# A change to a kernel

A Trainium2 kernel in raw Bass. Each change is traced through the code before it is run; then its result is given, and at the end why.

## The inputs

From the reference program:

~~~python
kernel_name = 'mk_adj_ffn_d1_adj_r2_86e5a4'
~~~

The reference program's inputs, by name, type and shape:

~~~text
x: float32 [512, 128]
adj: int32 [512, 512]
L0_gnn_h_neigh: float32 [512, 128]
L0_gnn_Wq: float32 [128, 128]
L0_gnn_bq: float32 [128]
L0_gnn_Wk: float32 [128, 128]
L0_gnn_bk: float32 [128]
L0_gnn_Wv: float32 [128, 128]
L0_gnn_bv: float32 [128]
L0_gnn_Wo: float32 [128, 128]
L0_gnn_bo: float32 [128]
L0_gnn_E: float32 [2, 128]
L0_ffn_Wr: float32 [128, 8]
L0_ffn_br: float32 [8]
L0_ffn_ln_g: float32 [8, 128]
L0_ffn_ln_b: float32 [8, 128]
L0_ffn_W1: float32 [8, 128, 512]
L0_ffn_b1: float32 [8, 512]
L0_ffn_W2: float32 [8, 512, 128]
L0_ffn_b2: float32 [8, 128]
~~~

## The kernel

This version passes the check below. Parts that the changes do not touch are left out, as marked.

~~~python
from contextlib import ExitStack
import concourse.bass as bass
from concourse import mybir
ALU = mybir.AluOpType
ACT = mybir.ActivationFunctionType
F32 = mybir.dt.float32
F32R = mybir.dt.float32r
BF16 = mybir.dt.bfloat16
I32 = mybir.dt.int32
U32 = mybir.dt.uint32
P = 128
EPS = 1e-5
MASKED = -1e9
LOWEST_MAX = -1e8
TINY = 1e-30
HEAD_ROWS = 32
PARTS = 2
def gnn_ffn_kernel(nc, x, adj, h_neigh, Wq, bq, Wk, bk, Wv, bv, Wo, bo, E, Wr, br, ln_g, ln_b, W1, b1, W2, b2, out):
    T, D = x.shape
    N = h_neigh.shape[0]
    NE, _, F = W1.shape
    NT, NI, FC = T // P, N // P, F // P
    DH = 16
    H = D // DH
    G = 4
    NG = H // G
    HT = 2
    NHALF = NT // HT
    TOK = HT * P
    NU = NHALF * NG
    KROWS = 96
    MAXROW = 4 * DH
    assert D == P and N == 512 and T == 512 and H == 8
    NS_U = HT * G
    NIP = NI // 2
    NX_U = NIP * G
    LEAD = NS_U + 6
    NP_RING = 2 * G
    NXE_RING = 3
    NH_RING = 8
    HALF_E = NE * FC
    C_E1, C_BK, C_BQ, NEARLY = 0, 1, 2, 3
    C_B1, C_G, C_B = NEARLY, NEARLY + NE * FC, NEARLY + NE * FC + NE
    NROWS = NE * FC + 2 * NE
    with ExitStack() as ctx:
        def sb(name, shape, dt):
            return ctx.enter_context(nc.sbuf_tensor(name, shape, dt))
        def sem(name):
            return ctx.enter_context(nc.semaphore(name))
        bank = [ctx.enter_context(nc.psum_tensor(f"bank{i}", [P, 512], F32)) for i in range(8)]
        S_BANK, X_BANK, O_BANK, MISC = [0, 1], [2, 3, 4], [5, 6], 7
        x_sb = sb("x_sb", [P, NT, D], F32)
        adj_sb = sb("adj_sb", [P, NT, N], I32)
        hn_sb = sb("hn_sb", [P, NI, D], F32)
        w_sb = sb("w_sb", [P, 3, D], F32)
        wo_sb = sb("wo_sb", [P, D], F32)
        rows_early = sb("rows_early", [NEARLY, D], F32)
        rows = sb("rows", [NROWS, D], F32)
        bv_bc = sb("bv_bc", [P, D], F32)
        bo_bc = sb("bo_bc", [P, D], F32)
# ... lines 61 to 65 left out
        ident = sb("ident", [P, P], F32)
        identb = sb("identb", [P, P], BF16)
        pick_q = sb("pick_q", [P, PARTS, H, MAXROW], F32R)
        pick_k = sb("pick_k", [P, PARTS, H, MAXROW], F32R)
        half_pow = sb("half_pow", [P, NT], F32)
        euler = sb("euler", [P, HT], F32)
        expert_no = sb("expert_no", [P, NE], F32)
        stats = sb("stats", [P, NT, 6], F32)
# ... lines 74 to 79 left out
        wT = sb("wT", [P, 4, D], F32)
        cols = sb("cols", [P, NEARLY + NROWS], F32)
        msgT = sb("msgT", [P, N], F32)
        q_full = sb("q_full", [P, T], F32)
        q_part = sb("q_part", [P, PARTS, T], F32R)
        k_part = sb("k_part", [P, PARTS, N], F32R)
        QA = sb("QA", [KROWS, H, T], F32R)
        KA = sb("KA", [KROWS, H, N], F32R)
        Va = sb("Va", [P, NI, H, HEAD_ROWS], F32)
        maskb = sb("maskb", [P, NT, N], BF16)
# ... lines 90 to 95 left out
        PT = sb("PT", [P, NP_RING, 512], F32)
# ... lines 97 to 124 left out
        k_full = xe[:, 0:N // TOK, :].rearrange("p a n -> p (a n)")
        xe_part = sb("xe_part", [P, NXE_RING, PARTS, TOK], F32R)
        hid = PT[:, :, 0:TOK]
        acc = sb("acc", [P, 2, NT, D], F32)
        in_hn, in_w, in_wo, in_rows, in_bc, in_adj = (sem(n) for n in ("in_hn", "in_w", "in_wo", "in_rows", "in_bc", "in_adj"))
        in_x = [sem(f"in_x_{half}") for half in range(NHALF)]
        in_early, cols_early_ready, early_done = sem("in_early"), sem("cols_early_ready"), sem("early_done")
        in_adj2, in_bc2 = sem("in_adj2"), sem("in_bc2")
        in_small, in_w1, in_w2 = sem("in_small"), [sem(f"in_w1_{e}") for e in range(NE)], [sem(f"in_w2_{e}") for e in range(NE)]
        ident_ready, pick_zero, pick_ready, const_ready, pool_step = sem("ident_ready"), sem("pick_zero"), sem("pick_ready"), sem("const_ready"), sem("pool_step")
        dve_step, act_step = sem("dve_step"), sem("act_step")
        var1_ready, rstd1_ready, xn1_ready, xn1T_ready = sem("var1_ready"), sem("rstd1_ready"), sem("xn1_ready"), sem("xn1T_ready")
        xT_done, w_done, hT_done, rows_done, wo_done, q_done, k_done, v_done, mT_done = (
            sem(n) for n in ("xT_done", "w_done", "hT_done", "rows_done", "wo_done", "q_done", "k_done", "v_done", "mT_done"))
        wT_ready, cols_ready, msgT_ready, kfull_ready, qpart_ready, kpart_ready = (
            sem(n) for n in ("wT_ready", "cols_ready", "msgT_ready", "kfull_ready", "qpart_ready", "kpart_ready"))
        va_ready, maskb_ready, maskT_ready, woT_ready, xb_ready = (
            sem(n) for n in ("va_ready", "maskb_ready", "maskT_ready", "woT_ready", "xb_ready"))
        maskb2_ready = sem("maskb2_ready")
# ... lines 144 to 155 left out
            sem(n) for n in ("w1hi_ready", "w1part_ready", "xe_ready", "f1_done", "hid_ready", "f2_done", "y_used", "stored"))
        block = ctx.enter_context(nc.Block())
        unit = [(half, g) for half in range(NHALF) for g in range(NG)]
        picks = [(what, pair) for g in range(NG) for what in (0, 1) for pair in (2 * g, 2 * g + 1)]
        picks += [(2, pair) for pair in range(H // 2)]
        PICK_BANK = [4, 6, 3]
        def tile_of(r):
            return r // 2 % HT, 2 * (r // (2 * HT)) + r % 2
        @block.sync
        def _(sp):
            sp.dma_start(x_sb[:, 0:HT, :], x[0:TOK, :].rearrange("(t p) d -> p t d", p=P)).then_inc(in_x[0], 16)
            sp.dma_start(rows_early[C_E1:C_E1 + 1, :], E[1:2, :]).then_inc(in_early, 16)
            sp.dma_start(w_sb[:, 1, :], Wk).then_inc(in_w, 16)
            sp.dma_start(w_sb[:, 0, :], Wq).then_inc(in_w, 16)
            sp.dma_start(adj_sb[:, 0:HT, :], adj[0:TOK, :].rearrange("(t p) n -> p t n", p=P)).then_inc(in_adj, 16)
            sp.dma_start(x_sb[:, HT:NT, :], x[TOK:T, :].rearrange("(t p) d -> p t d", p=P)).then_inc(in_x[1], 16)
            sp.dma_start(adj_sb[:, HT:NT, :], adj[TOK:T, :].rearrange("(t p) n -> p t n", p=P)).then_inc(in_adj2, 16)
            sp.dma_start(wo_sb[:], Wo).then_inc(in_wo, 16)
            for e in range(NE):
                sp.dma_start(w1_sb[:, e, :], W1[e]).then_inc(in_w1[e], 16)
            for u, (half, g) in enumerate(unit):
                sp.wait_ge(nmaxT_ready, u + 1)
                sp.dma_start(QA[MAXROW:MAXROW + PARTS, G * g:G * g + G, half * TOK:(half + 1) * TOK].bitcast(F32),
                             nmaxT[:, u, :]).then_inc(nmax_in, 16)
                if u < NE // 2:
                    for e in (2 * u, 2 * u + 1):
                        sp.dma_start(w2_sb[:, e, :, :], W2[e].rearrange("(c p) d -> p c d", p=P)).then_inc(in_w2[e], 16)
            for half in range(NHALF):
                sp.wait_ge(y_used, NE * (half + 1))
                sp.dma_start(out[half * TOK:(half + 1) * TOK, :].rearrange("(t p) d -> p t d", p=P),
                             acc[:, (NE - 1) % 2, half * HT:(half + 1) * HT, :]).then_inc(stored, 16)
            sp.wait_ge(stored, 16 * NHALF)
        @block.gpsimd
        def _(pool):
            steps = [0]
            def step(ins):
                steps[0] += 1
                ins.then_inc(pool_step, 1)
                pool.wait_ge(pool_step, steps[0])
            step(pool.memset(ident[:], 0.0))
            pool.affine_select(out=ident[:], in_=ident[:], compare_op=ALU.not_equal, fill=1.0, base=0,
                               pattern=[[-1, P]], channel_multiplier=1).then_inc(ident_ready, 1)
            pool.memset(half_pow[:], -0.5)
            pool.memset(euler[:], 2.718281828459045)
            step(pool.memset(identb[:], 0.0))
            pool.affine_select(out=identb[:], in_=identb[:], compare_op=ALU.not_equal, fill=1.0, base=0,
                               pattern=[[-1, P]], channel_multiplier=1).then_inc(ident_ready, 1)
            for half in range(NHALF):
                pool.wait_ge(var1_ready, half + 1)
                pool.tensor_tensor(rstd[:, half * HT:(half + 1) * HT], var_eps[:, half * HT:(half + 1) * HT],
                                   half_pow[:, 0:HT], ALU.pow).then_inc(rstd1_ready, 1)
                pool.wait_ge(rstd1_ready, half + 1)
                pool.memset((KA, QA)[half][MAXROW:KROWS, :, :].bitcast(F32), (1.0, 0.0)[half]).then_inc(const_ready, 1)
                pool.wait_ge(const_ready, half + 1)
            pool.dma_start(bv_bc[:], bv.partition_broadcast(P)).then_inc(in_bc, 16)
            pool.memset(Va[:], 0.0).then_inc(const_ready, 1)
            pool.wait_ge(const_ready, 3)
            pool.memset(Va[:, :, :, DH:DH + 1], 1.0).then_inc(const_ready, 1)
            pool.wait_ge(const_ready, 4)
            pool.dma_start(rows[0:NE * FC, :], b1.rearrange("e (c p) -> (e c) p", p=P)).then_inc(in_rows, 16)
            pool.dma_start(rows[NE * FC:NE * FC + NE, :], ln_g).then_inc(in_rows, 16)
            pool.dma_start(rows[NE * FC + NE:NROWS, :], ln_b).then_inc(in_rows, 16)
            pool.dma_start(bo_bc[:], bo.partition_broadcast(P)).then_inc(in_bc2, 16)
            pool.dma_start(br_bc[:], br.partition_broadcast(P)).then_inc(in_bc2, 16)
            pool.dma_start(wr_sb[:], Wr).then_inc(in_small, 16)
            pool.dma_start(b2_sb[:], b2).then_inc(in_small, 16)
            pool.wait_ge(in_adj2, 16)
            for t in range(HT, NT):
                pool.tensor_scalar(maskb[:, t, :], adj_sb[:, t, :], 0.0, MASKED, ALU.is_equal, ALU.mult).then_inc(maskb2_ready, 1)
            pool.iota(expert_no[:], pattern=[[1, NE]], base=0, channel_multiplier=0,
                      allow_small_or_imprecise_dtypes=True).then_inc(const_ready, 1)
            pool.wait_ge(in_bc2, 32)
            for t in range(NT):
                last = pool.tensor_tensor(xb[:, t, :], x_sb[:, t, :], bo_bc[:], ALU.add)
            last.then_inc(xb_ready, 1)
            def w1_rest(e):
                pool.wait_ge(w1hi_ready, e + 1)
                pool.tensor_tensor(w1_part[:, e, 1, :], w1_sb[:, e, :], w1_part[:, e, 0, :].bitcast(F32),
                                   ALU.subtract).then_inc(w1part_ready, 1)
            for e in range(NE // 2):
                w1_rest(e)
            for half in range(NHALF):
                ts = slice(half * HT, (half + 1) * HT)
                pool.wait_ge(vw_ready, half + 1)
                pool.tensor_tensor(rvw[:, ts, :].rearrange("p t k -> p (t k)"), vw[:, ts, :].rearrange("p t k -> p (t k)"),
                                   half_pow[:], ALU.pow).then_inc(rvw_ready, 1)
                pool.wait_ge(gap_ready, half + 1)
                pool.tensor_tensor(egap[:, ts], euler[:], gap[:, ts], ALU.pow).then_inc(egap_ready, 1)
                if half == 0:
                    for e in range(NE // 2, NE):
                        w1_rest(e)
        @block.tensor
        def _(pe):
            misc_uses = [(cols_early_ready, 1)]
            pe.wait_ge(ident_ready, 1)
            pe.wait_ge(in_hn, 16)
            for i in range(NI):
                last = pe.transpose(bank[2][:, i * P:(i + 1) * P], hn_sb[:, i, :], ident[:])
            last.then_inc(hT_done, 1)
            pe.wait_ge(in_early, 16 * NEARLY)
            pe.transpose(bank[MISC][:, 0:NEARLY], rows_early[:], ident[0:NEARLY, 0:NEARLY]).then_inc(early_done, 1)
            pe.wait_ge(in_w, 48)
            for k in range(3):
                last = pe.transpose(bank[1][:, k * P:(k + 1) * P], w_sb[:, k, :], ident[:])
            last.then_inc(w_done, 1)
            def transpose_xn1(half):
                pe.wait_ge(xn1_ready, half + 1)
                if half == 1:
                    pe.wait_ge(msgT_ready, 1)
                for k in range(HT):
                    last = pe.transpose(bank[(0, 2)[half]][:, k * P:(k + 1) * P], xn1[:, half * HT + k, :], ident[:])
                last.then_inc(xT_done, 1)
            def project_q(half):
                pe.wait_ge(xn1T_ready, half + 1)
                b = bank[(3, 2)[half]][:, half * TOK:(half + 1) * TOK]
                pe.matmul(b, wT[:, 0, :], xn1T[:, half * TOK:(half + 1) * TOK], start=True, stop=True).then_inc(q_done, 1)
            def project_v():
                for i in range(NI):
                    last = pe.matmul(bank[5][:, i * P:(i + 1) * P], msgT[:, i * P:(i + 1) * P], wT[:, 2, :], start=True, stop=True)
                last.then_inc(v_done, 1)
            transpose_xn1(0)
            pe.wait_ge(wT_ready, 1)
            pe.wait_ge(msgT_ready, 1)
            pe.matmul(bank[4][:], wT[:, 1, :], msgT[:], start=True, stop=True).then_inc(k_done, 1)
            project_q(0)
            def pick(n):
                what, pair = picks[n]
                half = max(what - 1, 0)
                at = slice(0, N) if what == 0 else slice(half * TOK, (half + 1) * TOK)
                src, pick_w = (k_part, pick_k) if what == 0 else (q_part, pick_q)
                if what == 0:
                    pe.wait_ge(kpart_ready, 1)
                else:
                    pe.wait_ge(qpart_ready, half + 1)
                pe.wait_ge(pick_ready, 2 * PARTS)
                if n >= len(PICK_BANK):
                    pe.wait_ge(heads_ready, 2 * (n - len(PICK_BANK) + 1))
                b = bank[PICK_BANK[n % len(PICK_BANK)]]
                for part in range(PARTS):
                    last = pe.matmul(b[:, at], pick_w[:, part, 2 * pair:2 * pair + 2, :].rearrange("p a r -> p (a r)"),
                                     src[:, part, at], start=(part == 0), stop=(part == PARTS - 1))
                last.then_inc(picked, 1)
            def score(n):
                u, r = n // NS_U, n % NS_U
                half, g = unit[u]
                t, j = tile_of(r)
                t += half * HT
                if t % HT == 0:
                    pe.wait_ge(heads_ready, 2 * picks.index((1 + half, (G * g + j) // 2)) + 1 + j % 2)
                if n >= 2:
                    pe.wait_ge(s_used, n - 1)
                pe.matmul(bank[S_BANK[n % 2]][:], QA[:, G * g + j, t * P:(t + 1) * P], KA[:, G * g + j, :],
                          start=True, stop=True).then_inc(s_done, 1)
            def transpose_maxima(u):
                pe.wait_ge(nmax_ready, u + 1)
                misc_free()
                for t in range(HT):
                    last = pe.transpose(bank[MISC][0:PARTS * G, t * P:(t + 1) * P],
                                        nmax_part[:, u, t, :, :].bitcast(F32).rearrange("p a b -> p (a b)"), ident[:])
                last.then_inc(nmaxT_done, 1)
                misc_uses.append((nmaxT_ready, u + 1))
            def misc_free():
                if misc_uses:
                    pe.wait_ge(*misc_uses[-1])
# ... lines 320 to 353 left out
            def transpose_output(u):
                pe.wait_ge(o_ready, u + 1)
                misc_free()
                for t in range(HT):
                    last = pe.transpose(bank[MISC][:, t * P:(t + 1) * P], O_sb[:, u, t * P:(t + 1) * P], ident[:])
                last.then_inc(oT_done, 1)
                misc_uses.append((onat_ready, u + 1))
            def transpose_normalised(half):
                misc_free()
                for t in range(HT):
                    last = pe.transpose(bank[MISC][:, t * P:(t + 1) * P],
                                        o_nat[:, half, t, :, :].rearrange("p h d -> p (h d)"), ident[:])
                last.then_inc(onatT_done, 1)
                misc_uses.append((onatT_ready, half + 1))
            def project(half):
                misc_free()
                for t in range(HT):
                    last = pe.matmul(bank[MISC][:, t * P:(t + 1) * P], o_natT[:, half, t * P:(t + 1) * P], wT[:, 3, :],
                                     start=True, stop=True)
                last.then_inc(proj_done, 1)
                misc_uses.append((x2_ready, half + 1))
            def transpose_xn2(half):
                pe.wait_ge(xn2_ready, half + 1)
                misc_free()
                for t in range(HT):
                    last = pe.transpose(bank[MISC][:, t * P:(t + 1) * P], xn2[:, half * HT + t, :], ident[:])
                last.then_inc(xn2T_done, 1)
                misc_uses.append((xn2T_ready, half + 1))
            def route(half):
                pe.wait_ge(in_small, 32)
                misc_free()
                for t in range(HT):
                    last = pe.matmul(bank[MISC][:, t * NE:(t + 1) * NE], xn2T[:, half, t * P:(t + 1) * P], wr_sb[:],
                                     start=True, stop=True)
                last.then_inc(logits_done, 1)
                misc_uses.append((logits_used, half + 1))
            def transpose_weights(half):
                pe.wait_ge(wexp_ready, half + 1)
                misc_free()
                for t in range(HT):
                    last = pe.transpose(bank[MISC][0:NE, t * P:(t + 1) * P], wexp[:, half * HT + t, :], ident[:])
                last.then_inc(wexpT_done, 1)
                misc_uses.append((wexpT_ready, half + 1))
            def output_bias(half):
                misc_free()
                for t in range(HT):
                    last = pe.matmul(bank[MISC][:, t * P:(t + 1) * P], wexpT[:, half, t * P:(t + 1) * P], b2_sb[:],
                                     start=True, stop=True)
                last.then_inc(b2_done, 1)
                misc_uses.append((acc0_ready, half + 1))
# ... lines 404 to 431 left out
            def transpose_masks(half):
                pe.wait_ge(ident_ready, 2)
                if half == 0:
                    pe.wait_ge(maskb_ready, HT)
                else:
                    pe.wait_ge(maskb2_ready, HT)
                misc_free()
                b = bank[MISC][:].bitcast(BF16)
                for i in range(NI):
                    for k in range(HT):
                        last = pe.transpose(b[:, i * TOK + k * P:i * TOK + (k + 1) * P],
                                            maskb[:, half * HT + k, i * P:(i + 1) * P], identb[:])
                last.then_inc(mT_done, 1)
                misc_uses.append((maskT_ready, half + 1))
            pick(0)
            pick(1)
            pick(2)
            pe.wait_ge(const_ready, 2)
            for n in range(G):
                score(n)
            pick(3)
            project_v()
            for n in range(G, NS_U):
                score(n)
                pick(n)
            transpose_xn1(1)
            transpose_masks(0)
            project_q(1)
            pe.wait_ge(in_rows, 16 * 3)
            pe.wait_ge(in_wo, 16)
            misc_free()
            pe.transpose(bank[MISC][:, 0:NROWS], rows[:], ident[0:NROWS, 0:NROWS])
            pe.transpose(bank[MISC][:, P:2 * P], wo_sb[:], ident[:]).then_inc(rows_done, 1)
            misc_uses.append((woT_ready, 1))
            for n in range(NS_U, NS_U + 2):
# ... lines 467 to 497 left out
        def _(act):
            steps = [0]
            act.dma_start(hn_sb[:], h_neigh.rearrange("(i p) d -> p i d", p=P)).then_inc(in_hn, 16)
            act.dma_start(rows_early[C_BK:C_BK + 1, :], bk.rearrange("(a d) -> a d", a=1)).then_inc(in_early, 16)
            act.dma_start(rows_early[C_BQ:C_BQ + 1, :], bq.rearrange("(a d) -> a d", a=1)).then_inc(in_early, 16)
            act.dma_start(w_sb[:, 2, :], Wv).then_inc(in_w, 16)
            act.wait_ge(early_done, 1)
            act.activation(cols[:, 0:NEARLY], bank[MISC][:, 0:NEARLY], ACT.Copy).then_inc(cols_early_ready, 1)
            act.wait_ge(cols_early_ready, 1)
            act.wait_ge(hT_done, 1)
            act.activation(msgT[:], bank[2][:], ACT.Identity, bias=cols[:, C_E1:C_E1 + 1]).then_inc(msgT_ready, 1)
            act.wait_ge(w_done, 1)
            act.activation(wT[:, 0:3, :].rearrange("p a d -> p (a d)"), bank[1][:, 0:3 * P], ACT.Copy).then_inc(wT_ready, 1)
            act.wait_ge(k_done, 1)
            act.activation(k_full[:], bank[4][:], ACT.Identity, bias=cols[:, C_BK:C_BK + 1]).then_inc(kfull_ready, 1)
            def heads(n):
                what, pair = picks[n]
                at = slice(0, N) if what == 0 else slice((what - 1) * TOK, what * TOK)
                act.wait_ge(picked, n + 1)
                for a in range(2):
                    act.activation((QA if what else KA)[0:MAXROW, 2 * pair + a, at],
                                   bank[PICK_BANK[n % len(PICK_BANK)]][64 * a:64 * (a + 1), at], ACT.Copy).then_inc(heads_ready, 1)
            for n in range(H):
                heads(n)
            act.wait_ge(xT_done, 2)
            act.activation(xn1T[:, TOK:T], bank[2][:, 0:TOK], ACT.Copy).then_inc(xn1T_ready, 1)
            def masks(half):
                act.wait_ge(mT_done, half + 1)
                act.activation(maskT[:, :, half * TOK:(half + 1) * TOK], bank[MISC][:].bitcast(BF16).rearrange("p (i t) -> p i t", i=NI),
                               ACT.Copy).then_inc(maskT_ready, 1)
# ... lines 528 to 532 left out
            def maxima(u):
                act.wait_ge(nmaxT_done, u + 1)
                act.activation(nmaxT[:, u, :], bank[MISC][0:PARTS * G, 0:TOK], ACT.Copy).then_inc(nmaxT_ready, 1)
            def exponential(n):
                act.wait_ge(st_done, n + 1)
                if n >= NP_RING:
                    act.wait_ge(pv_done, n // G - 1)
                act.activation(PT[:, n % NP_RING, :], bank[X_BANK[n % len(X_BANK)]][:], ACT.Exp).then_inc(exp_done, 1)
            def output(u):
                act.wait_ge(pv_done, NIP * (u + 1))
                act.activation(O_sb[:, u, :], bank[O_BANK[u % 2]][:, 0:TOK], ACT.Copy).then_inc(o_ready, 1)
            def w1_rounded(e):
                act.wait_ge(in_w1[e], 16)
                act.activation(w1_part[:, e, 0, :], w1_sb[:, e, :], ACT.Copy).then_inc(w1hi_ready, 1)
            def from_misc(done, dst, ready, half, rows_=P):
                act.wait_ge(done, half + 1)
                act.activation(dst, bank[MISC][0:rows_, 0:TOK], ACT.Copy).then_inc(ready, 1)
# ... lines 550 to 583 left out
        def _(dve):
            steps = [0]
            def step(ins):
                steps[0] += 1
                ins.then_inc(dve_step, 1)
                dve.wait_ge(dve_step, steps[0])
            def first_norm(half):
                ts = range(half * HT, (half + 1) * HT)
                dve.wait_ge(in_x[half], 16)
                for t in ts:
                    last = dve.bn_stats(stats[:, t, :], x_sb[:, t, :])
                step(last)
                for t in ts:
                    last = dve.bn_aggr(mv[:, t, :], stats[:, t, :])
                step(last)
                dve.tensor_scalar(var_eps[:, half * HT:(half + 1) * HT], mv[:, half * HT:(half + 1) * HT, 1], EPS, None,
                                  ALU.add).then_inc(var1_ready, 1)
            def first_norm_b(half):
                dve.wait_ge(rstd1_ready, half + 1)
                for t in range(half * HT, (half + 1) * HT):
                    last = dve.tensor_scalar(xn1[:, t, :], x_sb[:, t, :], mv[:, t, 0:1], rstd[:, t:t + 1], ALU.subtract, ALU.mult)
                last.then_inc(xn1_ready, 1)
            def queries(half):
                at = slice(half * TOK, (half + 1) * TOK)
                dve.wait_ge(q_done, half + 1)
                step(dve.tensor_scalar(q_full[:, at], bank[(3, 2)[half]][:, at], cols[:, C_BQ:C_BQ + 1], float(DH) ** -0.5,
                                       ALU.add, ALU.mult))
                step(dve.tensor_copy(q_part[:, 0, at], q_full[:, at]))
                dve.tensor_tensor(q_part[:, 1, at], q_full[:, at], q_part[:, 0, at].bitcast(F32), ALU.subtract).then_inc(qpart_ready, 1)
            dve.memset(pick_q[:].bitcast(F32), 0.0).then_inc(pick_zero, 1)
            dve.memset(pick_k[:].bitcast(F32), 0.0).then_inc(pick_zero, 1)
            first_norm(0)
            dve.wait_ge(pick_zero, 2)
            dve.wait_ge(ident_ready, 1)
            head_rows = ident[:].rearrange("p (h d) -> p h d", d=DH).unsqueeze(2).broadcast_to([P, H, 2, DH])
            for part in range(PARTS):
                q_cols = pick_q[:, part, :, :].rearrange("p h (c r d) -> p h c r d", c=2, d=DH)[:, :, part, :, :]
                k_cols = pick_k[:, part, :, :].rearrange("p h (r c d) -> p h r c d", c=2, d=DH)[:, :, :, part, :]
                dve.tensor_copy(q_cols, head_rows).then_inc(pick_ready, 1)
                dve.tensor_copy(k_cols, head_rows).then_inc(pick_ready, 1)
            first_norm_b(0)
            dve.wait_ge(xT_done, 1)
            dve.tensor_copy(xn1T[:, 0:TOK], bank[0][:, 0:TOK]).then_inc(xn1T_ready, 1)
            first_norm(1)
            dve.wait_ge(kfull_ready, 1)
            step(dve.tensor_copy(k_part[:, 0, :], k_full[:]))
            dve.tensor_tensor(k_part[:, 1, :], k_full[:], k_part[:, 0, :].bitcast(F32), ALU.subtract).then_inc(kpart_ready, 1)
            dve.wait_ge(cols_early_ready, 1)
            queries(0)
            dve.wait_ge(in_adj, 16)
            for t in range(HT):
                dve.tensor_scalar(maskb[:, t, :], adj_sb[:, t, :], 0.0, MASKED, ALU.is_equal, ALU.mult).then_inc(maskb_ready, 1)
            first_norm_b(1)
            def values():
                dve.wait_ge(v_done, 1)
                dve.wait_ge(in_bc, 16)
                dve.wait_ge(const_ready, 4)
                for i in range(NI):
                    last = dve.tensor_tensor(Va[:, i, :, 0:DH], bank[5][:, i * P:(i + 1) * P].rearrange("p (h d) -> p h d", d=DH),
                                             bv_bc[:].rearrange("p (h d) -> p h d", d=DH), ALU.add)
                last.then_inc(va_ready, 1)
            def maximum(n):
                u, r = n // NS_U, n % NS_U
                t, j = tile_of(r)
                if n == 0:
                    dve.wait_ge(maskb_ready, HT)
                if n == NG * NS_U:
                    dve.wait_ge(maskb2_ready, HT)
                dve.wait_ge(s_done, n + 1)
                dve.tensor_tensor_reduce(out=junk[:, n % 2, :], in0=bank[S_BANK[n % 2]][:],
                                         in1=maskb[:, unit[u][0] * HT + t, :], scale=1.0, scalar=-3e38,
                                         op0=ALU.add, op1=ALU.max, accum_out=mx[:, u, t * G + j:t * G + j + 1]).then_inc(s_used, 1)
            def negative_maxima(u):
                dve.wait_ge(s_used, NS_U * (u + 1))
                nm = nmax[:, u, :].rearrange("p (t j) -> p t j", j=G)
                step(dve.tensor_scalar(nmax[:, u, :], mx[:, u, :], LOWEST_MAX, -1.0, ALU.max, ALU.mult))
                step(dve.tensor_copy(nmax_part[:, u, :, 0, :], nm))
                dve.tensor_tensor(nmax_part[:, u, :, 1, :], nm, nmax_part[:, u, :, 0, :].bitcast(F32),
                                  ALU.subtract).then_inc(nmax_ready, 1)
            def normalise(u):
                half, g = unit[u]
                dve.wait_ge(oT_done, u + 1)
                o = bank[MISC][:, 0:TOK].rearrange("p (t j r) -> p t j r", t=HT, j=G)
                d = den[:, u, :].rearrange("p (t j) -> p t j", j=G)
                step(dve.tensor_scalar(d, o[:, :, :, DH], TINY, None, ALU.max))
                step(dve.reciprocal(rden[:, u, :], den[:, u, :]))
                for t in range(HT):
                    r = rden[:, u, t * G:(t + 1) * G].unsqueeze(2).broadcast_to([P, G, DH])
                    last = dve.tensor_tensor(o_nat[:, half, t, G * g:G * g + G, :], o[:, t, :, 0:DH], r, ALU.mult)
                last.then_inc(onat_ready, 1)
# ... lines 674 to 688 left out
            def second_norms_b(half):
                ts = slice(half * HT, (half + 1) * HT)
                dve.wait_ge(rvw_ready, half + 1)
                for t in range(half * HT, (half + 1) * HT):
                    last = dve.tensor_scalar(xn2[:, t, :], x2[:, t, :], mv2[:, t, 0:1], rvw[:, t, 1:2], ALU.subtract, ALU.mult)
                last.then_inc(xn2_ready, 1)
                step(dve.tensor_tensor(sw[:, ts], vw[:, ts, 1], rvw[:, ts, 1], ALU.mult))
                step(dve.tensor_tensor(sdb[:, ts], sw[:, ts], rvw[:, ts, 0], ALU.mult))
# ... lines 697 to 714 left out
            def router_b(half):
                ts, tiles = slice(half * HT, (half + 1) * HT), range(half * HT, (half + 1) * HT)
                dve.wait_ge(egap_ready, half + 1)
                step(dve.tensor_scalar(dgap[:, ts], egap[:, ts], 1.0, None, ALU.add))
                step(dve.reciprocal(wtop[:, ts, 0], dgap[:, ts]))
                step(dve.tensor_tensor(wtop[:, ts, 1], wtop[:, ts, 0], egap[:, ts], ALU.mult))
                dve.wait_ge(const_ready, 5)
                for t in tiles:
                    dve.tensor_scalar(wfirst[:, t, :], expert_no[:], top_no[:, t, 0:1], wtop[:, t, 0:1], ALU.is_equal, ALU.mult)
                    last = dve.tensor_scalar(wsecond[:, t, :], expert_no[:], top_no[:, t, 1:2], wtop[:, t, 1:2], ALU.is_equal, ALU.mult)
                step(last)
                dve.tensor_tensor(wexp[:, ts, :], wfirst[:, ts, :], wsecond[:, ts, :], ALU.add).then_inc(wexp_ready, 1)
            def start_sum(half):
                ts = slice(half * HT, (half + 1) * HT)
                dve.wait_ge(b2_done, half + 1)
                dve.tensor_tensor(acc[:, 1, ts, :], bank[MISC][:, 0:TOK].rearrange("p (t d) -> p t d", d=D), x2[:, ts, :],
                                  ALU.add).then_inc(acc0_ready, 1)
                dve.wait_ge(acc0_ready, half + 1)
            def expert_in(m):
                half, e = m // NE, m % NE
                if e == 0:
                    dve.wait_ge(cols_ready, 1)
                    dve.wait_ge(xn2T_ready, half + 1)
                if m >= NXE_RING:
                    dve.wait_ge(f1_done, FC * (m - NXE_RING + 1))
                z = m % NXE_RING
                step(dve.tensor_scalar(xe[:, z, :], xn2T[:, half, :], cols[:, C_G + e:C_G + e + 1], cols[:, C_B + e:C_B + e + 1],
                                       ALU.mult, ALU.add))
                step(dve.tensor_copy(xe_part[:, z, 0, :], xe[:, z, :]))
                dve.tensor_tensor(xe_part[:, z, 1, :], xe[:, z, :], xe_part[:, z, 0, :].bitcast(F32), ALU.subtract).then_inc(xe_ready, 1)
            def add_expert(m):
                half, e = m // NE, m % NE
                if e == 0:
                    dve.wait_ge(wexp_ready, half + 1)
                dve.wait_ge(f2_done, FC * (m + 1))
                for k in range(HT):
                    t = half * HT + k
                    last = dve.scalar_tensor_tensor(out=acc[:, e % 2, t, :], in0=bank[S_BANK[m % 2]][:, k * P:(k + 1) * P],
                                                    scalar=wexp[:, t, e:e + 1], in1=acc[:, 1 - e % 2, t, :],
                                                    op0=ALU.mult, op1=ALU.add)
                last.then_inc(y_used, 1)
                dve.wait_ge(y_used, m + 1)
# ... lines 757 to 791 left out
_INS = ['x', 'adj', 'L0_gnn_h_neigh', 'L0_gnn_Wq', 'L0_gnn_bq', 'L0_gnn_Wk', 'L0_gnn_bk', 'L0_gnn_Wv', 'L0_gnn_bv',
        'L0_gnn_Wo', 'L0_gnn_bo', 'L0_gnn_E', 'L0_ffn_Wr', 'L0_ffn_br', 'L0_ffn_ln_g', 'L0_ffn_ln_b', 'L0_ffn_W1',
        'L0_ffn_b1', 'L0_ffn_W2', 'L0_ffn_b2']
_OUTS = [((512, 128), 'float32')]
def kernel(**inputs):
# ... lines 797 to 802 left out
    for name in _INS:
        a = _np.ascontiguousarray(inputs[name])
        arrays[f"in_{name}_dram"] = a
        args.append(nc.dram_tensor(f"in_{name}_dram", a.shape, _mybir.dt.from_np(a.dtype), kind="ExternalInput").ap())
    for i, (shape, dtype) in enumerate(_OUTS):
        dt = _mybir.dt.from_np(_np.dtype(dtype))
        args.append(nc.dram_tensor(f"out_{i}_dram", shape, dt, kind="ExternalOutput").ap())
# ... lines 810 to 814 left out
~~~

## The check

Each version is built for the chip and then run in the instruction-level simulator with its race detector on. The run must end, and the outputs must be finite and agree with the reference within bounds. A version can fail by a data race, a semaphore race, a deadlock, NaN or inf, wrong values, a read of memory that it has not written, or a refusal by the build. The simulator fills memory that was never written with NaN and refuses most reads of bytes that still belong to an earlier tile.

## Change 1, to the kernel above

~~~diff
--- before.py
+++ after.py
@@ -30,6 +30,7 @@
     NU = NHALF * NG
     KROWS = 96
     MAXROW = 4 * DH
+    WARM0, WARM1, WARM2 = 6, 0, 0
     assert D == P and N == 512 and T == 512 and H == 8
     NS_U = HT * G
     NIP = NI // 2
@@ -54,7 +55,8 @@
         hn_sb = sb("hn_sb", [P, NI, D], F32)
         w_sb = sb("w_sb", [P, 3, D], F32)
         wo_sb = sb("wo_sb", [P, D], F32)
-        rows_early = sb("rows_early", [NEARLY, D], F32)
+        row_e1 = sb("row_e1", [1, D], F32)
+        rows_qk = sb("rows_qk", [2, D], F32)
         rows = sb("rows", [NROWS, D], F32)
         bv_bc = sb("bv_bc", [P, D], F32)
         bo_bc = sb("bo_bc", [P, D], F32)
@@ -67,6 +69,8 @@
         identb = sb("identb", [P, P], BF16)
         pick_q = sb("pick_q", [P, PARTS, H, MAXROW], F32R)
         pick_k = sb("pick_k", [P, PARTS, H, MAXROW], F32R)
+        warm = sb("warm", [P, 512], BF16)
+        scrap = sb("scrap", [P, 1], F32)
         half_pow = sb("half_pow", [P, NT], F32)
         euler = sb("euler", [P, HT], F32)
         expert_no = sb("expert_no", [P, NE], F32)
@@ -80,7 +84,7 @@
         wT = sb("wT", [P, 4, D], F32)
         cols = sb("cols", [P, NEARLY + NROWS], F32)
         msgT = sb("msgT", [P, N], F32)
-        q_full = sb("q_full", [P, T], F32)
+        q_full = sb("q_full", [P, TOK], F32)
         q_part = sb("q_part", [P, PARTS, T], F32R)
         k_part = sb("k_part", [P, PARTS, N], F32R)
         QA = sb("QA", [KROWS, H, T], F32R)
@@ -126,9 +130,14 @@
         xe_part = sb("xe_part", [P, NXE_RING, PARTS, TOK], F32R)
         hid = PT[:, :, 0:TOK]
         acc = sb("acc", [P, 2, NT, D], F32)
-        in_hn, in_w, in_wo, in_rows, in_bc, in_adj = (sem(n) for n in ("in_hn", "in_w", "in_wo", "in_rows", "in_bc", "in_adj"))
+        in_hn, in_wo, in_rows, in_bc, in_adj = (sem(n) for n in ("in_hn", "in_wo", "in_rows", "in_bc", "in_adj"))
         in_x = [sem(f"in_x_{half}") for half in range(NHALF)]
-        in_early, cols_early_ready, early_done = sem("in_early"), sem("cols_early_ready"), sem("early_done")
+        in_e1, in_bias_rows, in_wk, in_wq, in_wv = (sem(n) for n in ("in_e1", "in_bias_rows", "in_wk", "in_wq", "in_wv"))
+        e1_ready, cols_early_ready, early_done = sem("e1_ready"), sem("cols_early_ready"), sem("early_done")
+        wq_done, wk_done, wv_done, wqT_ready, wkT_ready, wvT_ready, khi_ready = (
+            sem(n) for n in ("wq_done", "wk_done", "wv_done", "wqT_ready", "wkT_ready", "wvT_ready", "khi_ready"))
+        va_const_ready, expert_no_ready, warm_ready, half_pow_ready = (
+            sem(n) for n in ("va_const_ready", "expert_no_ready", "warm_ready", "half_pow_ready"))
         in_adj2, in_bc2 = sem("in_adj2"), sem("in_bc2")
         in_small, in_w1, in_w2 = sem("in_small"), [sem(f"in_w1_{e}") for e in range(NE)], [sem(f"in_w2_{e}") for e in range(NE)]
         ident_ready, pick_zero, pick_ready, const_ready, pool_step = sem("ident_ready"), sem("pick_zero"), sem("pick_ready"), sem("const_ready"), sem("pool_step")
@@ -156,7 +165,7 @@
             sem(n) for n in ("w1hi_ready", "w1part_ready", "xe_ready", "f1_done", "hid_ready", "f2_done", "y_used", "stored"))
         block = ctx.enter_context(nc.Block())
         unit = [(half, g) for half in range(NHALF) for g in range(NG)]
-        picks = [(what, pair) for g in range(NG) for what in (0, 1) for pair in (2 * g, 2 * g + 1)]
+        picks = [(what, pair) for pair in range(H // 2) for what in (0, 1)]
         picks += [(2, pair) for pair in range(H // 2)]
         PICK_BANK = [4, 6, 3]
         def tile_of(r):
@@ -164,13 +173,17 @@
         @block.sync
         def _(sp):
             sp.dma_start(x_sb[:, 0:HT, :], x[0:TOK, :].rearrange("(t p) d -> p t d", p=P)).then_inc(in_x[0], 16)
-            sp.dma_start(rows_early[C_E1:C_E1 + 1, :], E[1:2, :]).then_inc(in_early, 16)
-            sp.dma_start(w_sb[:, 1, :], Wk).then_inc(in_w, 16)
-            sp.dma_start(w_sb[:, 0, :], Wq).then_inc(in_w, 16)
+            sp.dma_start(w_sb[:, 1, :], Wk).then_inc(in_wk, 16)
+            sp.dma_start(rows_qk[0:1, :], bk.rearrange("(a d) -> a d", a=1)).then_inc(in_bias_rows, 16)
+            sp.dma_start(rows_qk[1:2, :], bq.rearrange("(a d) -> a d", a=1)).then_inc(in_bias_rows, 16)
             sp.dma_start(adj_sb[:, 0:HT, :], adj[0:TOK, :].rearrange("(t p) n -> p t n", p=P)).then_inc(in_adj, 16)
-            sp.dma_start(x_sb[:, HT:NT, :], x[TOK:T, :].rearrange("(t p) d -> p t d", p=P)).then_inc(in_x[1], 16)
+            sp.dma_start(w_sb[:, 2, :], Wv).then_inc(in_wv, 16)
             sp.dma_start(adj_sb[:, HT:NT, :], adj[TOK:T, :].rearrange("(t p) n -> p t n", p=P)).then_inc(in_adj2, 16)
+            sp.dma_start(bv_bc[:], bv.partition_broadcast(P)).then_inc(in_bc, 16)
             sp.dma_start(wo_sb[:], Wo).then_inc(in_wo, 16)
+            sp.dma_start(rows[0:NE * FC, :], b1.rearrange("e (c p) -> (e c) p", p=P)).then_inc(in_rows, 16)
+            sp.dma_start(rows[NE * FC:NE * FC + NE, :], ln_g).then_inc(in_rows, 16)
+            sp.dma_start(rows[NE * FC + NE:NROWS, :], ln_b).then_inc(in_rows, 16)
             for e in range(NE):
                 sp.dma_start(w1_sb[:, e, :], W1[e]).then_inc(in_w1[e], 16)
             for u, (half, g) in enumerate(unit):
@@ -192,38 +205,46 @@
                 steps[0] += 1
                 ins.then_inc(pool_step, 1)
                 pool.wait_ge(pool_step, steps[0])
+            pool.dma_start(row_e1[:], E[1:2, :]).then_inc(in_e1, 16)
             step(pool.memset(ident[:], 0.0))
             pool.affine_select(out=ident[:], in_=ident[:], compare_op=ALU.not_equal, fill=1.0, base=0,
                                pattern=[[-1, P]], channel_multiplier=1).then_inc(ident_ready, 1)
             pool.memset(half_pow[:], -0.5)
-            pool.memset(euler[:], 2.718281828459045)
-            step(pool.memset(identb[:], 0.0))
-            pool.affine_select(out=identb[:], in_=identb[:], compare_op=ALU.not_equal, fill=1.0, base=0,
-                               pattern=[[-1, P]], channel_multiplier=1).then_inc(ident_ready, 1)
-            for half in range(NHALF):
+            step(pool.memset(euler[:], 2.718281828459045))
+            def rest_rows(dst, value):
+                rest[0] += 1
+                pool.memset(dst.bitcast(F32), value).then_inc(const_ready, 1)
+            def first_rstd(half):
+                pool.wait_ge(const_ready, rest[0])
                 pool.wait_ge(var1_ready, half + 1)
                 pool.tensor_tensor(rstd[:, half * HT:(half + 1) * HT], var_eps[:, half * HT:(half + 1) * HT],
                                    half_pow[:, 0:HT], ALU.pow).then_inc(rstd1_ready, 1)
                 pool.wait_ge(rstd1_ready, half + 1)
-                pool.memset((KA, QA)[half][MAXROW:KROWS, :, :].bitcast(F32), (1.0, 0.0)[half]).then_inc(const_ready, 1)
-                pool.wait_ge(const_ready, half + 1)
-            pool.dma_start(bv_bc[:], bv.partition_broadcast(P)).then_inc(in_bc, 16)
-            pool.memset(Va[:], 0.0).then_inc(const_ready, 1)
-            pool.wait_ge(const_ready, 3)
-            pool.memset(Va[:, :, :, DH:DH + 1], 1.0).then_inc(const_ready, 1)
-            pool.wait_ge(const_ready, 4)
-            pool.dma_start(rows[0:NE * FC, :], b1.rearrange("e (c p) -> (e c) p", p=P)).then_inc(in_rows, 16)
-            pool.dma_start(rows[NE * FC:NE * FC + NE, :], ln_g).then_inc(in_rows, 16)
-            pool.dma_start(rows[NE * FC + NE:NROWS, :], ln_b).then_inc(in_rows, 16)
+            rest = [0]
+            rest_rows(QA[MAXROW:KROWS, 0:G, 0:TOK], 0.0)
+            first_rstd(0)
+            rest_rows(KA[MAXROW:KROWS, 0:G, :], 1.0)
+            first_rstd(1)
+            rest_rows(QA[MAXROW:KROWS, G:H, 0:TOK], 0.0)
+            rest_rows(KA[MAXROW:KROWS, G:H, :], 1.0)
+            pool.wait_ge(const_ready, rest[0])
+            step(pool.memset(identb[:], 0.0))
+            pool.affine_select(out=identb[:], in_=identb[:], compare_op=ALU.not_equal, fill=1.0, base=0,
+                               pattern=[[-1, P]], channel_multiplier=1).then_inc(ident_ready, 1)
+            step(pool.memset(Va[:], 0.0))
+            pool.memset(Va[:, :, :, DH:DH + 1], 1.0).then_inc(va_const_ready, 1)
+            pool.wait_ge(va_const_ready, 1)
+            rest_rows(QA[MAXROW:KROWS, :, TOK:T], 0.0)
+            pool.wait_ge(const_ready, rest[0])
+            pool.wait_ge(in_adj2, 16)
+            for t in range(HT, NT):
+                pool.tensor_scalar(maskb[:, t, :], adj_sb[:, t, :], 0.0, MASKED, ALU.is_equal, ALU.mult).then_inc(maskb2_ready, 1)
+            pool.iota(expert_no[:], pattern=[[1, NE]], base=0, channel_multiplier=0,
+                      allow_small_or_imprecise_dtypes=True).then_inc(expert_no_ready, 1)
             pool.dma_start(bo_bc[:], bo.partition_broadcast(P)).then_inc(in_bc2, 16)
             pool.dma_start(br_bc[:], br.partition_broadcast(P)).then_inc(in_bc2, 16)
             pool.dma_start(wr_sb[:], Wr).then_inc(in_small, 16)
             pool.dma_start(b2_sb[:], b2).then_inc(in_small, 16)
-            pool.wait_ge(in_adj2, 16)
-            for t in range(HT, NT):
-                pool.tensor_scalar(maskb[:, t, :], adj_sb[:, t, :], 0.0, MASKED, ALU.is_equal, ALU.mult).then_inc(maskb2_ready, 1)
-            pool.iota(expert_no[:], pattern=[[1, NE]], base=0, channel_multiplier=0,
-                      allow_small_or_imprecise_dtypes=True).then_inc(const_ready, 1)
             pool.wait_ge(in_bc2, 32)
             for t in range(NT):
                 last = pool.tensor_tensor(xb[:, t, :], x_sb[:, t, :], bo_bc[:], ALU.add)
@@ -247,17 +268,22 @@
         @block.tensor
         def _(pe):
             misc_uses = [(cols_early_ready, 1)]
+            def keep_warm(times):
+                for _ in range(times):
+                    pe.matmul(bank[5][:], warm[:, 0:P], warm[:], start=True, stop=True)
+            pe.wait_ge(warm_ready, 1)
+            keep_warm(WARM0)
             pe.wait_ge(ident_ready, 1)
             pe.wait_ge(in_hn, 16)
             for i in range(NI):
                 last = pe.transpose(bank[2][:, i * P:(i + 1) * P], hn_sb[:, i, :], ident[:])
             last.then_inc(hT_done, 1)
-            pe.wait_ge(in_early, 16 * NEARLY)
-            pe.transpose(bank[MISC][:, 0:NEARLY], rows_early[:], ident[0:NEARLY, 0:NEARLY]).then_inc(early_done, 1)
-            pe.wait_ge(in_w, 48)
-            for k in range(3):
-                last = pe.transpose(bank[1][:, k * P:(k + 1) * P], w_sb[:, k, :], ident[:])
-            last.then_inc(w_done, 1)
+            pe.wait_ge(in_e1, 16)
+            pe.transpose(bank[MISC][:, C_E1:C_E1 + 1], row_e1[:], ident[0:1, 0:1]).then_inc(early_done, 1)
+            pe.wait_ge(in_wk, 16)
+            pe.transpose(bank[1][:, P:2 * P], w_sb[:, 1, :], ident[:]).then_inc(wk_done, 1)
+            pe.wait_ge(in_wq, 16)
+            pe.transpose(bank[6][:, 0:P], w_sb[:, 0, :], ident[:]).then_inc(wq_done, 1)
             def transpose_xn1(half):
                 pe.wait_ge(xn1_ready, half + 1)
                 if half == 1:
@@ -267,17 +293,27 @@
                 last.then_inc(xT_done, 1)
             def project_q(half):
                 pe.wait_ge(xn1T_ready, half + 1)
+                pe.wait_ge(wqT_ready, 1)
                 b = bank[(3, 2)[half]][:, half * TOK:(half + 1) * TOK]
                 pe.matmul(b, wT[:, 0, :], xn1T[:, half * TOK:(half + 1) * TOK], start=True, stop=True).then_inc(q_done, 1)
+            def transpose_wv():
+                pe.wait_ge(in_wv, 16)
+                pe.wait_ge(wqT_ready, 1)
+                pe.transpose(bank[6][:, 0:P], w_sb[:, 2, :], ident[:]).then_inc(wv_done, 1)
             def project_v():
+                pe.wait_ge(wvT_ready, 1)
                 for i in range(NI):
                     last = pe.matmul(bank[5][:, i * P:(i + 1) * P], msgT[:, i * P:(i + 1) * P], wT[:, 2, :], start=True, stop=True)
                 last.then_inc(v_done, 1)
             transpose_xn1(0)
-            pe.wait_ge(wT_ready, 1)
+            pe.wait_ge(in_bias_rows, 32)
+            pe.transpose(bank[MISC][:, C_BK:C_BQ + 1], rows_qk[:], ident[0:2, 0:2]).then_inc(early_done, 1)
+            pe.wait_ge(wkT_ready, 1)
             pe.wait_ge(msgT_ready, 1)
             pe.matmul(bank[4][:], wT[:, 1, :], msgT[:], start=True, stop=True).then_inc(k_done, 1)
             project_q(0)
+            transpose_wv()
+            keep_warm(WARM1)
             def pick(n):
                 what, pair = picks[n]
                 half = max(what - 1, 0)
@@ -288,6 +324,8 @@
                 else:
                     pe.wait_ge(qpart_ready, half + 1)
                 pe.wait_ge(pick_ready, 2 * PARTS)
+                if n == 1:
+                    pe.wait_ge(wvT_ready, 1)
                 if n >= len(PICK_BANK):
                     pe.wait_ge(heads_ready, 2 * (n - len(PICK_BANK) + 1))
                 b = bank[PICK_BANK[n % len(PICK_BANK)]]
@@ -300,6 +338,10 @@
                 half, g = unit[u]
                 t, j = tile_of(r)
                 t += half * HT
+                if n == NS_U:
+                    pe.wait_ge(const_ready, 4)
+                if n == NG * NS_U:
+                    pe.wait_ge(const_ready, 5)
                 if t % HT == 0:
                     pe.wait_ge(heads_ready, 2 * picks.index((1 + half, (G * g + j) // 2)) + 1 + j % 2)
                 if n >= 2:
@@ -445,15 +487,13 @@
                 misc_uses.append((maskT_ready, half + 1))
             pick(0)
             pick(1)
-            pick(2)
+            keep_warm(WARM2)
             pe.wait_ge(const_ready, 2)
-            for n in range(G):
+            for n in range(NS_U):
                 score(n)
-            pick(3)
+                if n < H - 2:
+                    pick(n + 2)
             project_v()
-            for n in range(G, NS_U):
-                score(n)
-                pick(n)
             transpose_xn1(1)
             transpose_masks(0)
             project_q(1)
@@ -498,18 +538,25 @@
         def _(act):
             steps = [0]
             act.dma_start(hn_sb[:], h_neigh.rearrange("(i p) d -> p i d", p=P)).then_inc(in_hn, 16)
-            act.dma_start(rows_early[C_BK:C_BK + 1, :], bk.rearrange("(a d) -> a d", a=1)).then_inc(in_early, 16)
-            act.dma_start(rows_early[C_BQ:C_BQ + 1, :], bq.rearrange("(a d) -> a d", a=1)).then_inc(in_early, 16)
-            act.dma_start(w_sb[:, 2, :], Wv).then_inc(in_w, 16)
+            act.dma_start(w_sb[:, 0, :], Wq).then_inc(in_wq, 16)
+            act.dma_start(x_sb[:, HT:NT, :], x[TOK:T, :].rearrange("(t p) d -> p t d", p=P)).then_inc(in_x[1], 16)
+            act.wait_ge(warm_ready, 1)
+            act.activation(scrap[:], warm[:, 0:1], ACT.Exp)
             act.wait_ge(early_done, 1)
-            act.activation(cols[:, 0:NEARLY], bank[MISC][:, 0:NEARLY], ACT.Copy).then_inc(cols_early_ready, 1)
-            act.wait_ge(cols_early_ready, 1)
+            act.activation(cols[:, C_E1:C_E1 + 1], bank[MISC][:, C_E1:C_E1 + 1], ACT.Copy).then_inc(e1_ready, 1)
+            act.wait_ge(e1_ready, 1)
             act.wait_ge(hT_done, 1)
             act.activation(msgT[:], bank[2][:], ACT.Identity, bias=cols[:, C_E1:C_E1 + 1]).then_inc(msgT_ready, 1)
-            act.wait_ge(w_done, 1)
-            act.activation(wT[:, 0:3, :].rearrange("p a d -> p (a d)"), bank[1][:, 0:3 * P], ACT.Copy).then_inc(wT_ready, 1)
+            act.wait_ge(wk_done, 1)
+            act.activation(wT[:, 1, :], bank[1][:, P:2 * P], ACT.Copy).then_inc(wkT_ready, 1)
+            act.wait_ge(early_done, 2)
+            act.activation(cols[:, C_BK:C_BQ + 1], bank[MISC][:, C_BK:C_BQ + 1], ACT.Copy).then_inc(cols_early_ready, 1)
+            act.wait_ge(cols_early_ready, 1)
             act.wait_ge(k_done, 1)
+            act.activation(k_part[:, 0, :], bank[4][:], ACT.Identity, bias=cols[:, C_BK:C_BK + 1]).then_inc(khi_ready, 1)
             act.activation(k_full[:], bank[4][:], ACT.Identity, bias=cols[:, C_BK:C_BK + 1]).then_inc(kfull_ready, 1)
+            act.wait_ge(wv_done, 1)
+            act.activation(wT[:, 2, :], bank[6][:, 0:P], ACT.Copy).then_inc(wvT_ready, 1)
             def heads(n):
                 what, pair = picks[n]
                 at = slice(0, N) if what == 0 else slice((what - 1) * TOK, what * TOK)
@@ -606,10 +653,11 @@
             def queries(half):
                 at = slice(half * TOK, (half + 1) * TOK)
                 dve.wait_ge(q_done, half + 1)
-                step(dve.tensor_scalar(q_full[:, at], bank[(3, 2)[half]][:, at], cols[:, C_BQ:C_BQ + 1], float(DH) ** -0.5,
+                step(dve.tensor_scalar(q_full[:], bank[(3, 2)[half]][:, at], cols[:, C_BQ:C_BQ + 1], float(DH) ** -0.5,
                                        ALU.add, ALU.mult))
-                step(dve.tensor_copy(q_part[:, 0, at], q_full[:, at]))
-                dve.tensor_tensor(q_part[:, 1, at], q_full[:, at], q_part[:, 0, at].bitcast(F32), ALU.subtract).then_inc(qpart_ready, 1)
+                step(dve.tensor_copy(q_part[:, 0, at], q_full[:]))
+                dve.tensor_tensor(q_part[:, 1, at], q_full[:], q_part[:, 0, at].bitcast(F32), ALU.subtract).then_inc(qpart_ready, 1)
+            dve.memset(warm[:], 0.0).then_inc(warm_ready, 1)
             dve.memset(pick_q[:].bitcast(F32), 0.0).then_inc(pick_zero, 1)
             dve.memset(pick_k[:].bitcast(F32), 0.0).then_inc(pick_zero, 1)
             first_norm(0)
@@ -622,14 +670,16 @@
                 dve.tensor_copy(q_cols, head_rows).then_inc(pick_ready, 1)
                 dve.tensor_copy(k_cols, head_rows).then_inc(pick_ready, 1)
             first_norm_b(0)
+            dve.wait_ge(wq_done, 1)
+            dve.tensor_copy(wT[:, 0, :], bank[6][:, 0:P]).then_inc(wqT_ready, 1)
             dve.wait_ge(xT_done, 1)
             dve.tensor_copy(xn1T[:, 0:TOK], bank[0][:, 0:TOK]).then_inc(xn1T_ready, 1)
             first_norm(1)
-            dve.wait_ge(kfull_ready, 1)
-            step(dve.tensor_copy(k_part[:, 0, :], k_full[:]))
-            dve.tensor_tensor(k_part[:, 1, :], k_full[:], k_part[:, 0, :].bitcast(F32), ALU.subtract).then_inc(kpart_ready, 1)
             dve.wait_ge(cols_early_ready, 1)
             queries(0)
+            dve.wait_ge(khi_ready, 1)
+            dve.wait_ge(kfull_ready, 1)
+            dve.tensor_tensor(k_part[:, 1, :], k_full[:], k_part[:, 0, :].bitcast(F32), ALU.subtract).then_inc(kpart_ready, 1)
             dve.wait_ge(in_adj, 16)
             for t in range(HT):
                 dve.tensor_scalar(maskb[:, t, :], adj_sb[:, t, :], 0.0, MASKED, ALU.is_equal, ALU.mult).then_inc(maskb_ready, 1)
@@ -637,7 +687,7 @@
             def values():
                 dve.wait_ge(v_done, 1)
                 dve.wait_ge(in_bc, 16)
-                dve.wait_ge(const_ready, 4)
+                dve.wait_ge(va_const_ready, 1)
                 for i in range(NI):
                     last = dve.tensor_tensor(Va[:, i, :, 0:DH], bank[5][:, i * P:(i + 1) * P].rearrange("p (h d) -> p h d", d=DH),
                                              bv_bc[:].rearrange("p (h d) -> p h d", d=DH), ALU.add)
@@ -718,7 +768,7 @@
                 step(dve.tensor_scalar(dgap[:, ts], egap[:, ts], 1.0, None, ALU.add))
                 step(dve.reciprocal(wtop[:, ts, 0], dgap[:, ts]))
                 step(dve.tensor_tensor(wtop[:, ts, 1], wtop[:, ts, 0], egap[:, ts], ALU.mult))
-                dve.wait_ge(const_ready, 5)
+                dve.wait_ge(expert_no_ready, 1)
                 for t in tiles:
                     dve.tensor_scalar(wfirst[:, t, :], expert_no[:], top_no[:, t, 0:1], wtop[:, t, 0:1], ALU.is_equal, ALU.mult)
                     last = dve.tensor_scalar(wsecond[:, t, :], expert_no[:], top_no[:, t, 1:2], wtop[:, t, 1:2], ALU.is_equal, ALU.mult)
~~~

### Trace

1. Hunks in order.
   - Constants: WARM0, WARM1, WARM2 = 6, 0, 0.
   - SBUF: `rows_early` becomes `row_e1` [1,D] and `rows_qk` [2,D]; `warm` and `scrap` are new; `q_full` shrinks to [P,TOK].
   - Semaphores: `in_w` and `in_early` are split; new ones cover each weight transpose, E1, khi, Va constants, expert_no and warm.
   - `picks` now alternates K and Q per pair.
   - DMAs move among the sync, scalar and gpsimd queues.
   - Pool: constant rows of QA/KA are written in five pieces on `const_ready`; Va, identb and iota move.
   - PE: warm matmuls go to bank 5; E1 and bias rows get separate transposes into bank 7; Wk goes to bank 1, Wq and Wv to bank 6. Score/pick order changes and `project_v` moves after score 7.
   - ACT: E1 column, msgT, wkT, bias columns, k_part high part, k_full and wvT are separate steps.
   - DVE: warm memset, wqT copy, queries before the k remainder, new waits in `values` and `router_b`.

2. New SBUF names: who writes first? `row_e1` comes from the pool DMA (in_e1, 16), and PE waits 16. `rows_qk` has two DMAs on in_bias_rows, and PE waits 32, so both must finish. Row 0 is bk and lands in column C_BK=1; row 1 is bq and lands in column 2. `warm` is written by the DVE memset, and both PE and ACT wait warm_ready 1. `scrap` is never read. Net growth is small: about 1 KiB for warm and 0.5 KiB for the extra row, less 1 KiB from q_full. Each name has its writer.

3. Is half_pow complete before the pow on Pool? `half_pow_ready` is never used. `step(pool.memset(euler...))` follows the half_pow memset and waits its completion; `first_rstd(0)` also waits const_ready 1. The queue is strict FIFO per core, and the wait on the later instruction's completion covers all eight cores. That closes it.

4. Constant rows. Increments: 1 = QA heads 0-3, tokens 0-255; 2 = KA heads 0-3; 3 = QA heads 4-7, first half; 4 = KA heads 4-7; 5 = QA all heads, tokens 256-511. All come from Pool in order. Scores 0-7 (unit 0, heads 0-3) follow a wait for 2. Score 8 waits 4, score 16 waits 5. The middle case n=8 reads heads 4-7 of the first half, covered by 3 and 4. The DMA of maxima into QA rows 64 and 65 follows the scores of its unit, hence the memset. Waits of 4 and 5 need every increment up to them. No gap.

5. Picks by hand. The list is (0,0),(1,0),(0,1),(1,1),(0,2),(1,2),(0,3),(1,3), then what=2. Banks cycle 4,6,3.
   - pick(0), bank 4: kpart_ready follows kfull_ready, so ACT has finished with bank 4.
   - pick(1), bank 6: waits wvT_ready; DVE's earlier read of bank 6 ended before wv_done via wqT_ready.
   - pick(2), bank 3: pick(1) already waited qpart_ready 1, so `queries(0)` has read bank 3.
   - pick(3) waits heads_ready 2; pick(7) waits 10, the reads of picks 0-4.
   - score(0) waits 2*1+1 = 3, score(1) 4, score(4) 7, score(5) 8. Picks 2 and 3 are issued after scores 0 and 1, before score 4. No cycle here.

6. K and Q values. ACT writes `k_part[:, 0, :]` from bank 4 with the bias; DVE waits khi_ready and kfull_ready before subtracting. PE's kpart_ready therefore covers both parts. For the shrunken q_full, `queries(1)` overwrites it after q_done 2, and PE reached that only after pick(1) waited qpart_ready 1. Reuse is ordered.

7. Startup cycle check. PE's `transpose_xn1(0)` needs DVE, Pool and the sync queue's DMA on in_x[0]. The second early transpose precedes the waits on wkT_ready and msgT_ready; ACT supplies those without needing early_done 2 first. DVE's wqT copy needs wq_done, issued before xn1. ACT's wv_done needs wqT_ready from DVE. There is no circular wait.

8. `project_v` moved from after score 3 to after score 7. DVE's `values` waits v_done 1. Its place among the `maximum` calls is in left-out lines, so no verdict rests on it. Its new wait, va_const_ready, follows both Va memsets through `step`.

9. Other banks. Bank 5: warm matmuls and project_v are both PE writes, and Wv results are read only after v_done. Bank 1: wkT_ready is waited before any score uses it. Bank 0: xn1T_ready is waited in project_q(0) before score 0. Bank 2: transpose_xn1(1) waits msgT_ready.

10. Bank 7. Formerly one transpose filled all three columns and ACT read them once. Now PE does:
    `pe.transpose(bank[MISC][:, C_E1:C_E1 + 1], row_e1[:], ident[0:1, 0:1]).then_inc(early_done, 1)`
    and later
    `pe.transpose(bank[MISC][:, C_BK:C_BQ + 1], rows_qk[:], ident[0:2, 0:2]).then_inc(early_done, 1)`.
    Between them ACT, at early_done 1, reads column 0 of bank 7 and increments e1_ready. What holds PE's second write until that read ends? PE's waits in between are in_wk 16, in_wq 16, xn1_ready 1 and in_bias_rows 32.

11. Follow each. in_wk and in_bias_rows are sync-queue DMAs. in_wq comes from a DMA that ACT issued before its read, so it says nothing about the read. xn1_ready comes from DVE after rstd1_ready, from Pool, after var1_ready, from DVE, after in_x[0]. None passes through ACT's activation. `e1_ready` is waited on by ACT alone. `pe.wait_ge(msgT_ready, 1)`, which would imply the read, stands after the second transpose; in transpose_xn1 that wait is under `if half == 1`. `misc_free()` is not called.

12. Do disjoint columns save it? Column 0 is read and columns 1-2 are written, on all 128 partitions of the same bank. The Trainium skill's PSUM page states that two engines on one bank and quadrant collide even at different addresses, and that guarding must be by bank rather than by address. So a PE write and an ACT read of bank 7 stand unordered. With favourable DMA timing the read ends long before, but no semaphore makes it so.

13. Remaining places. expert_no_ready guards the iota in router_b. ident_ready 2 still precedes the mask transposes. Transposes of K=1 and K=2 use matching identity slices and write fp32 PSUM. Nothing further found.

14. Weighing: the only fault established in printed lines is bank 7, where ACT's read of the E1 column is unordered with PE's bias-row transpose. It sits in the startup, ahead of everything else. The doubt is whether the detector treats disjoint columns of a bank as conflicting; the left-out DVE order is a lesser doubt. The forecast is a data race of the PSUM bank kind.

Verdict before the run: it fails with a data race (chance of passing: 33 in 100).

### Result

The version failed with a data race.

~~~text
PsumBankConflict: PSUM bank conflict (core 0): PE WRITE(bank7) and the earlier Activation READ(bank7) both use PSUM bank 7, partitions 0-31, and nothing orders them: the earlier instruction is Activation instruction #5 and engine PE is only synchronized with Activation instructions through #0.
Prior Instruction I-1181 : ACT Activation wait:S[early_done]>=1 out=[dt.float32@cols_set:[[51, 128], [1, 1]]] in=[dt.float32@bank7_set:[[512, 128], [1, 1]], 0, 1, 0] func=ActivationFunctionType.Copy  update:S[e1_ready]++1
Current Instruction I-190 :  PE Matmult wait:S[in_bias_rows]>=32 out=[dt.float32@bank7_set+1:[[512, 128], [1, 2]]] in=[dt.float32@ident_set:[[128, 2], [1, 2]], dt.float32@rows_qk_set:[[128, 2], [1, 128]]] start_tensor_calc=True stop_tensor_calc=True is_transpose=True tile_size=(32, 128) tile_position=(0, 0)  update:S[early_done]++1
~~~

## Trying a fix

Steps 10 to 12 found this fault: I-1181 is ACT's copy of the E1 column, updating e1_ready; I-190 is PE's transpose of rows_qk, waiting only for in_bias_rows>=32. PE is synchronized with Activation through #0, while the read is #5. PE needs e1_ready before that transpose.

~~~diff
--- before.py
+++ after.py
@@ -308,4 +308,5 @@
             transpose_xn1(0)
             pe.wait_ge(in_bias_rows, 32)
+            pe.wait_ge(e1_ready, 1)
             pe.transpose(bank[MISC][:, C_BK:C_BQ + 1], rows_qk[:], ident[0:2, 0:2]).then_inc(early_done, 1)
             pe.wait_ge(wkT_ready, 1)
~~~

The wait puts the bias-row transpose after ACT's read of bank 7. It adds no cycle: ACT's read needs only warm_ready and the first early_done, both available earlier. Later users of bank 7 start from cols_early_ready, and the printed hand-overs of banks 1 to 6 have their waits. The remaining risk is the moved project_v: if the left-out DVE code calls values before enough maxima, PE and DVE could deadlock. That placement seems unlikely. Chance of passing: 87 in 100.

The patched version passed the check.

The pass confirms that the one wait orders the bank-7 write after ACT's read, and that no second fault stops the run in the simulator; the patched version was not run on a chip. It cures the fault and keeps the whole change. PE gives up only the overlap of the bias-row transpose with that read. The forecast's "seems unlikely" about the place of `values` was a guess at left-out lines.

## Why change 1 failed

The deciding rule is from the Trainium skill's PSUM page: engines must be kept apart by bank and quadrant, not by address. Before the change one transpose filled all three columns, ACT read them once, and `misc_uses = [(cols_early_ready, 1)]` held the next `misc_free()` user of the bank.

A chip can be harmed: per that page an overlap raises `PSUM_COLLISION` and can corrupt the read, here the column added into `msgT`. Whether they overlap depends on timing (not run).

The trace in hindsight. The forecast was right. Steps 10 and 11 decided it, with the bank rule of step 12. The result settles the doubt of step 14: the checker does count disjoint columns of one bank as a conflict. Step 8 leaves the DVE order to left-out lines; the patched version, which leaves that order as it was, passed, which clears it for the simulator. Step 12's "favourable DMA timing" is a guess about timing that no run shows, and the verdict does not rest on it.

To carry over. When one write into a PSUM bank is split into several with a read by another engine in between, check that the next write to the same bank and 32-partition quadrant is ordered after that read, even when it goes to other columns. The order may come from a semaphore that the read raises, or from a later one that implies it. The same holds for any two engines that use one bank and quadrant.
